# A change to a kernel

A Trainium2 kernel in Tile for eight cores. Each change is traced through the code before it is run; then its result is given, and at the end why.

## The inputs

From the reference program:

~~~python
kernel_name = 'mk_adj_preln_d2_adj_r2_1636cf'
~~~

The reference program's inputs, by name, type and shape, before any split over the cores:

~~~text
x: bfloat16 [4096, 128]
adj: bfloat16 [4096, 4096]
L0_gnn_embed: bfloat16 [128, 128]
L0_gnn_layer: bfloat16 [256, 128]
L0_gnn_embed_bias: bfloat16 [128]
L0_gnn_layer_bias: bfloat16 [128]
L1_gnn_weight: bfloat16 [128, 128]
L1_gnn_bias: bfloat16 [128]
~~~

## The kernel

This version passes the check below.

~~~python
import contextlib
import ml_dtypes
import numpy as np
import concourse.bass as bass
from concourse import mybir
F32 = mybir.dt.float32
BF16 = mybir.dt.bfloat16
U16 = mybir.dt.uint16
I32 = mybir.dt.int32
U32 = mybir.dt.uint32
AF = mybir.ActivationFunctionType
OP = mybir.AluOpType
AX = mybir.AxisListType
GROUPS = [list(range(8))]
LN_EPS = 1e-5
EPS = 1e-7
MAX_TANH = float(np.float32(1.0 - 1e-6))
MAX_TANH2 = float(np.float32(np.float64(np.float32(1.0 - 1e-6)) ** 2))
STEP = 640.0
BIG = 262144.0
SIGN = 32768.0
TINY = 1e-30
NEG_MIN = float(np.finfo(np.float32).min)
def input_shard_spec():
    c8 = ("core_a", "core_b", "hbm")
    return {"x": (c8, None), "adj": (c8, None)}
def bq(ap, n=128):
    return ap.unsqueeze(2).to_broadcast([128, 4, n])
def bf2(ap):
    return ap.unsqueeze(1).to_broadcast([128, 2, 4])
def bf(ap):
    return ap.unsqueeze(1).to_broadcast([128, 4, ap.shape[-1]])
def kernel(tc, ins, outs):
    nc = tc.nc
    V, S, G, T = nc.vector, nc.scalar, nc.gpsimd, nc.tensor
    x, adj = ins["x"], ins["adj"]
    out = outs[0]
    bf16 = ml_dtypes.bfloat16
    ident_np = np.eye(128, dtype=np.float32)
    tri_np = np.triu(np.full((128, 128), STEP, np.float32), 1) + BIG * ident_np
    const_d = nc.inline_tensor(np.concatenate([ident_np, tri_np], axis=1).astype(bf16), name="const_mats")
    p = np.arange(128)
    digit_np = np.where(p[:, None] // 16 == np.arange(8)[None, :], (p % 16 + 1)[:, None], 0)
    before_np = (p[:, None] < p[None, :]).astype(np.float32)
    limit_np = np.tile(np.repeat([32, 64, 96, 224, 384], 4), (128, 1))
    packed = np.stack([np.where(p < 96, 1, 3), np.where(p < 96, 2, 3), 4 + p // 32], axis=1)
    slot_np = (packed[:, :, None] == np.arange(8)).astype(np.float32).reshape(128, 24)
    const2_np = np.concatenate([digit_np, before_np, np.ones((128, 128)), limit_np, slot_np], axis=1)
    rows = [np.arange(1, 385), np.arange(129, 225), np.arange(1, 33), np.arange(1, 97), np.arange(33, 65)] + [np.arange(1, 33)] * 4
    count_np = np.concatenate(rows)
    count_d = nc.inline_tensor(np.tile(count_np, (128, 1)).astype(np.uint16), name="const_count")
    const2_d = nc.inline_tensor(const2_np.astype(np.float32).astype(bf16), name="const_rank")
    tab = nc.dram_tensor("pool_table", [4097, 128], BF16)
    with contextlib.ExitStack() as st:
        pool = st.enter_context(tc.sbuf_pool(name="sb", bufs=1))
        rot = st.enter_context(tc.sbuf_pool(name="rot", bufs=6))
        mkp = st.enter_context(tc.sbuf_pool(name="mkp", bufs=8))
        ps = st.enter_context(tc.psum_pool(name="ps", bufs=1))
        def sb(name, shape, dt=F32):
            return pool.tile(shape, dt, name=name)
        xs = sb("xs", [128, 4, 128], BF16)
        nc.sync.dma_start(out=xs[:], in_=x[:, :].rearrange("(p q) f -> p q f", q=4))
        cm = sb("cm", [128, 256], BF16)
        nc.scalar.dma_start(out=cm[:], in_=const_d[:, :])
        ident, tri = cm[:, 0:128], cm[:, 128:256]
        we = sb("we", [128, 128], BF16)
        nc.scalar.dma_start(out=we[:], in_=ins["L0_gnn_embed"][:, :])
        b1 = sb("b1", [128, 128], BF16)
        G.dma_start(out=b1[:], in_=ins["L0_gnn_embed_bias"][:].partition_broadcast(128))
        an = [pool.tile([128, 4, 512], BF16, tag=f"an{c}", name=f"an{c}") for c in range(8)]
        adjr = adj[:, :].rearrange("(p q) j -> p q j", q=4)
        for c in range(8):
            nc.sync.dma_start(out=an[c][:], in_=adjr[:, :, c * 512 : (c + 1) * 512])
        wl = sb("wl", [128, 2, 128], BF16)
        b2 = sb("b2", [128, 128], BF16)
        b3 = sb("b3", [128, 1], BF16)
        wg = sb("wg", [128, 128], BF16)
        cm2 = sb("cm2", [128, 308], BF16)
        digit, before, ones2 = cm2[:, 0:8], cm2[:, 8:136], cm2[:, 136:264]
        limit, slot = cm2[:, 264:284], cm2[:, 284:308]
        count = sb("count", [128, 768], U16)
        ones16 = sb("ones16", [128, 16], BF16)
        V.memset(ones16[:], 1.0)
        ones = ones16[:, 0:1]
        ex = sb("ex", [128, 4])
        V.memset(ex[:], -0.5)
        nbig = sb("nbig", [128, 1])
        V.memset(nbig[:], -(BIG - SIGN))
        nsign = sb("nsign", [128, 1])
        V.memset(nsign[:], -SIGN)
        epsc = sb("epsc", [128, 1])
        V.memset(epsc[:], LN_EPS)
        zrow = sb("zrow", [1, 128], BF16)
        V.memset(zrow[:], 0.0)
        accd = sb("accd", [128, 512], BF16)
        at = sb("at", [128, 32, 512], BF16)
        w16 = sb("w16", [128, 32, 512], U16)
        uid = [0]
        def sc(shape=(128, 4)):
            uid[0] += 1
            return pool.tile(list(shape), F32, name=f"sc{uid[0]}")
        def tt(in0, in1, op, shape=(128, 4)):
            o = sc(shape)
            V.tensor_tensor(out=o[:], in0=in0, in1=in1, op=op)
            return o
        def ts(in0, s1, op0, s2=None, op1=None):
            o = sc()
            if op1 is None:
                V.tensor_scalar(out=o[:], in0=in0, scalar1=s1, scalar2=None, op0=op0)
            else:
                V.tensor_scalar(out=o[:], in0=in0, scalar1=s1, scalar2=s2, op0=op0, op1=op1)
            return o
        def stt(in0, s, in1, op0, op1):
            o = sc()
            V.scalar_tensor_tensor(out=o[:], in0=in0, scalar=s, in1=in1, op0=op0, op1=op1)
            return o
        def rowstats(src, mv, q):
            st6 = sc((128, 6))
            V.bn_stats(out=st6[:], in_=src)
            V.bn_aggr(out=mv[:, q], in_=st6[:])
        def rowstats4(srcs, mv):
            st6 = sc((128, 4, 6))
            for q in range(4):
                V.bn_stats(out=st6[:, q], in_=srcs[q])
            for q in range(4):
                V.bn_aggr(out=mv[:, q], in_=st6[:, q])
        def gather(tags, name, srcs):
            dsts = [pool.tile([128, 8, 256], BF16, tag=tags[k], name=f"{name}_{k}") for k in range(2)]
            with tc.collective(replica_groups=GROUPS, shared_outs=[d[:] for d in dsts], sems=2) as cc:
                incs = [
                    cc.remote_dma_broadcast_einops(dsts[k][:], srcs[k][:].rearrange("p q f -> p (q f)"), remote_sem=cc.sems[k], repeat="R p f -> S p R f")
                    for k in range(2)
                ]
                for k in range(2):
                    cc.wait_inc(cc.sems[k], incs[k], acquire=[dsts[k][:]])
            return dsts
        half_tiles = [4 * r + q for half in range(2) for r in range(8) for q in (2 * half, 2 * half + 1)]
        def block(gs, t):
            r, q = divmod(t, 4)
            return gs[q // 2][:, r, (q % 2) * 128 : (q % 2 + 1) * 128]
        def bias_col(w, b, name):
            junk = pool.tile([128, 128], F32, tag="jk", name=name + "_j")
            col = sb(name + "_c", [128, 1])
            V.scalar_tensor_tensor(out=junk[:], in0=w, scalar=1.0, in1=b[:], op0=OP.mult, op1=OP.mult, accum_out=col[:])
            colb = sb(name + "_cb", [128, 1], BF16)
            V.tensor_copy(out=colb[:], in_=col[:])
            return colb
        def sumsq(b, name):
            junk = pool.tile([128, 128], F32, tag="jk", name=name + "_j")
            col = sb(name, [128, 1])
            V.scalar_tensor_tensor(out=junk[:], in0=b[:], scalar=1.0, in1=b[:], op0=OP.mult, op1=OP.mult, accum_out=col[:])
            colp = sb(name + "p", [128, 1])
            V.tensor_scalar(out=colp[:], in0=col[:], scalar1=1.0, scalar2=None, op0=OP.add)
            return col, colp
        def root(src, power):
            lg = sc()
            S.activation(lg[:], src, AF.Ln)
            res = []
            for pw in power:
                o = sc()
                S.activation(o[:], lg[:], AF.Exp, scale=pw)
                res.append(o)
            return res
        def decay(v):
            e = sc()
            S.activation(e[:], v, AF.Exp, scale=-2.0)
            return e
        def bias_cols(y2, y2p, name):
            a1 = sb(name, [128, 1])
            V.tensor_scalar(out=a1[:], in0=y2[:], scalar1=-2.0, scalar2=2.0, op0=OP.mult, op1=OP.add)
            return y2, y2p, a1
        def mob_pre(rgg, gb, cols):
            rg2 = stt(gb, 2.0, rgg[:], OP.mult, OP.mult)
            a0 = ts(rg2[:], cols[1][:], OP.add)
            a2 = ts(rg2[:], -1.0, OP.mult, cols[1][:], OP.add)
            return rg2, a0, a2
        def mob(E, rgg, pre, cols, norm=False):
            rg2, a0, a2 = pre
            y2, y2p, a1 = cols
            t = tt(a2[:], E[:], OP.mult)
            u = ts(E[:], -1.0, OP.mult, 1.0, OP.add)
            e1 = ts(E[:], 1.0, OP.add)
            dp = stt(t[:], a1[:], E[:], OP.add, OP.mult)
            ug2 = tt(u[:], rg2[:], OP.mult)
            ec = stt(e1[:], EPS, e1[:], OP.mult, OP.mult)
            D = tt(dp[:], a0[:], OP.add)
            if norm:
                z = stt(e1[:], y2[:], ug2[:], OP.mult, OP.add)
                uu = tt(u[:], u[:], OP.mult)
            else:
                zz = stt(e1[:], y2p[:], ug2[:], OP.mult, OP.add)
                ur = tt(u[:], rgg[:], OP.mult)
            dc = tt(D[:], ec[:], OP.max)
            if norm:
                qe = tt(z[:], e1[:], OP.mult)
            else:
                urz = tt(ur[:], zz[:], OP.mult)
            rd = sc()
            V.reciprocal(rd[:], dc[:])
            w2 = None
            if norm:
                qq = tt(qe[:], uu[:], OP.add)
                be = stt(E[:], 4.0, rd[:], OP.mult, OP.mult)
                r2 = tt(rd[:], rd[:], OP.mult)
                qd = tt(qq[:], D[:], OP.mult)
                zz = stt(e1[:], y2p[:], ug2[:], OP.mult, OP.add)
                w2 = tt(qd[:], r2[:], OP.mult)
                ur = tt(u[:], rgg[:], OP.mult)
                low = ts(w2[:], EPS * EPS, OP.max)
                clw = ts(w2[:], EPS * EPS, OP.max, MAX_TANH2, OP.min)
                urz = tt(ur[:], zz[:], OP.mult)
                w2 = (low, clw)
            else:
                be = stt(E[:], 4.0, rd[:], OP.mult, OP.mult)
            al = tt(urz[:], rd[:], OP.mult)
            return al, be, w2
        tr_count = [0]
        def at_tr(n, _=None):
            r, u = divmod(n, 2)
            tag = "tp" if tr_count[0] % 5 in (0, 3) else "xr"
            tr_count[0] += 1
            tpa = ps.tile([128, 1024], BF16, tag=tag, bufs=2 if tag == "tp" else 3, name="tpa")
            for v in range(2):
                for q in range(4):
                    src = an[r][:, q].rearrange("p (k s) -> p s k", s=4)[:, 2 * u + v]
                    T.transpose(tpa[:, v * 512 + q * 128 : v * 512 + (q + 1) * 128], src, ident)
            return tpa
        def at_ev(n, tpa, eng):
            dst = at[:, 2 * n : 2 * n + 2].rearrange("p t i -> p (t i)")
            if eng == "a":
                S.copy(dst, tpa[:])
            else:
                V.tensor_copy(out=dst, in_=tpa[:])
        smc = ps.tile([128, 256], F32, tag="sm", bufs=1, name="smc")
        cnt = smc[:, 16:144].rearrange("p (q t) -> p q t", q=4)
        mks = {}
        def mask(r):
            mk = mkp.tile([128, 4, 512], BF16, name="mk")
            V.tensor_scalar(
                out=mk[:].rearrange("p t i -> p (t i)"),
                in0=at[:, 4 * r : 4 * r + 4].rearrange("p t i -> p (t i)"),
                scalar1=0.0, scalar2=None, op0=OP.not_equal,
            )
            mks[r] = mk
        xrs = {}
        def rank_mm(t, tag="xr"):
            mk = mks[t // 4]
            xr = ps.tile([128, 512], F32, tag=tag, bufs=3 if tag == "xr" else 1, name="xr")
            T.matmul(xr[:], lhsT=tri, rhs=mk[:, t % 4], start=True, stop=True)
            for q in range(4):
                n = min(16, 32 - t)
                T.matmul(cnt[:, q, t : t + n], lhsT=mk[:, t % 4, q * 128 : (q + 1) * 128], rhs=ones16[:, 0:n], start=True, stop=True)
            xrs[t] = xr
        def rank_ev(t, eng):
            xr = xrs.pop(t)
            if eng == "a":
                S.activation(w16[:, t], xr[:], AF.Relu, bias=nbig[:])
            else:
                V.tensor_scalar(out=w16[:, t], in0=xr[:], scalar1=BIG - SIGN, scalar2=0.0, op0=OP.subtract, op1=OP.max)
        m1 = {}
        def first_mask(r, eng=None, lo=0, hi=4):
            if r not in m1:
                m1[r] = pool.tile([128, 4, 512], BF16, tag=f"an{r}", name=f"m1_{r}")
            src, dst = w16[:, 4 * r : 4 * r + 4], m1[r][:]
            if eng is S:
                for v in range(lo, hi, 2):
                    sq = pool.tile([128, 1024], BF16, tag="t1", name="sq")
                    S.activation(sq[:].rearrange("p (t i) -> p t i", t=2), src[:, v : v + 2], AF.Square, bias=nsign[:])
                    S.activation(dst[:, v : v + 2], sq[:].rearrange("p (t i) -> p t i", t=2), AF.Relu, bias=1.0, scale=-1.0)
            elif eng is None:
                V.tensor_scalar(
                    out=dst[:, lo:hi].rearrange("p t i -> p (t i)"), in0=src[:, lo:hi].rearrange("p t i -> p (t i)"),
                    scalar1=SIGN, scalar2=None, op0=OP.is_equal,
                )
            else:
                for v in range(lo, hi):
                    eng.tensor_scalar(out=dst[:, v], in0=src[:, v], scalar1=SIGN, scalar2=None, op0=OP.is_equal)
        cds_ps = []
        def codes(t):
            if not cds_ps:
                for k in range(2):
                    cds_ps.append(ps.tile([128, 2, 256], F32, tag="tp", bufs=2, name=f"cd{k}"))
            r, qj = divmod(t, 4)
            for q in range(4):
                n = min(32, 8 * (8 - r))
                dst = cds_ps[q // 2][:, q % 2].rearrange("p (o s) -> p o s", s=4)[:, 8 * r : 8 * r + n, qj]
                T.matmul(dst, lhsT=w16[:, t, q * 128 : (q + 1) * 128].bitcast(BF16), rhs=cm2[:, 0:n], start=True, stop=True)
        queue = list(range(32))
        order = []
        def fill_mm(k=1, tag="xr"):
            for _ in range(k):
                if queue:
                    t = queue.pop(0)
                    rank_mm(t, tag)
                    order.append(t)
        pending_codes = []
        def fill_ev(eng):
            if order:
                t = order.pop(0)
                rank_ev(t, eng)
                pending_codes.append(t)
        def fill_codes(keep=2):
            while len(pending_codes) > keep:
                codes(pending_codes.pop(0))
        PE, ACT, DVE = mybir.EngineType.PE, mybir.EngineType.Activation, mybir.EngineType.DVE
        with tc.manual_schedule(engines={PE, ACT, DVE, mybir.EngineType.Pool}):
            S.preload_act_table_set("natural_log_exp_and_others")
            h = sb("h", [128, 4, 128], BF16)
            sqj = sb("sqj", [128, 4, 128])
            mv, s2u, gg, rs, rs2 = sc((128, 4, 2)), sc(), sc(), sc(), sc()
            rowstats4([xs[:, q] for q in range(4)], mv)
            for q in range(4):
                V.tensor_scalar(out=h[:, q], in0=xs[:, q], scalar1=mv[:, q, 0:1], scalar2=0.0, op0=OP.subtract, op1=OP.max)
                S.activation(sqj[:, q], h[:, q], AF.Square, accum_out=s2u[:, q : q + 1])
            vpe = ts(mv[:, :, 1], LN_EPS, OP.add)
            G.tensor_tensor(out=rs[:], in0=vpe[:], in1=ex[:], op=OP.pow)
            tp = ps.tile([128, 512], BF16, tag="acc", bufs=1, name="tp")
            for q in range(4):
                T.transpose(tp[:, q * 128 : (q + 1) * 128], h[:, q], ident)
            hT = pool.tile([128, 512], BF16, tag="hT", name="hT")
            V.tensor_copy(out=hT[:], in_=tp[:])
            V.reciprocal(rs2[:], vpe[:])
            junk = ps.tile([128, 512], F32, tag="acc", bufs=1, name="junk")
            def keep_warm(k):
                for _ in range(k):
                    T.matmul(junk[:, 0:256], lhsT=ident, rhs=cm[:, 0:256], start=True, stop=True)
            g = ps.tile([128, 4, 128], F32, tag="w", bufs=1, name="g")
            for q in range(4):
                T.matmul(g[:, q], lhsT=hT[:, q * 128 : (q + 1) * 128], rhs=we[:], start=True, stop=True)
            ta0 = at_tr(0)
            ta1 = at_tr(1)
            s2h = tt(s2u[:], rs2[:], OP.mult)
            lo = ts(s2h[:], EPS * EPS, OP.max)
            cl = ts(s2h[:], EPS * EPS, OP.max, MAX_TANH2, OP.min)
            l1, l2 = sc(), sc()
            (rn,) = root(lo[:], (-0.5,))
            S.activation(l2[:], cl[:], AF.Ln, bias=1.0, scale=-1.0)
            n = stt(rn[:], 1.0 / MAX_TANH, cl[:], OP.max, OP.mult)
            for q in range(4):
                S.activation(sqj[:, q], g[:, q], AF.Square, accum_out=gg[:, q : q + 1])
                if q == 1:
                    S.activation(l1[:], n[:], AF.Ln, bias=1.0)
            eb = bias_col(we[:], b1, "eb")
            ycols = bias_cols(*sumsq(b1, "y1"), "y1a")
            for q in range(4):
                T.matmul(smc[:, q : q + 1], lhsT=hT[:, q * 128 : (q + 1) * 128], rhs=eb[:], start=True, stop=True)
            ta2 = at_tr(2)
            keep_warm(3)
            ggc = ts(gg[:], TINY, OP.max)
            rtg, rgg = root(ggc[:], (0.5, -0.5))
            kr = tt(rn[:], rs[:], OP.mult)
            ta = stt(l2[:], -0.5, l1[:], OP.mult, OP.add)
            tk = tt(ta[:], kr[:], OP.mult)
            ta3 = at_tr(3)
            keep_warm(3)
            nv = tt(tk[:], rtg[:], OP.mult)
            eg = decay(nv[:])
            at_ev(0, ta0, "a")
            at_ev(1, ta1, "a")
            pre = mob_pre(rgg, smc[:, 0:4], ycols)
            ta4 = at_tr(4)
            keep_warm(8)
            ta5 = at_tr(5)
            keep_warm(8)
            ta6 = at_tr(6)
            keep_warm(8)
            al, be, (low, clw) = mob(eg, rgg, pre, ycols, norm=True)
            l1w, l2w = sc(), sc()
            t1 = pool.tile([128, 4, 128], F32, tag="t1", name="t1")
            t2 = pool.tile([128, 4, 128], F32, tag="t2", name="t2")
            lgw, rnw = sc(), sc()
            for q in (0, 1):
                S.activation(t2[:, q], b1[:], AF.Copy, scale=be[:, q : q + 1])
            S.activation(lgw[:], low[:], AF.Ln)
            S.activation(l2w[:], clw[:], AF.Ln, bias=1.0, scale=-1.0)
            S.activation(rnw[:], lgw[:], AF.Exp, scale=-0.5)
            for q in (2, 3):
                S.activation(t2[:, q], b1[:], AF.Copy, scale=be[:, q : q + 1])
            for q in range(4):
                V.scalar_tensor_tensor(out=t1[:, q], in0=g[:, q], scalar=al[:, q : q + 1], in1=t2[:, q], op0=OP.mult, op1=OP.add)
                if q == 1:
                    nw = stt(rnw[:], 1.0 / MAX_TANH, clw[:], OP.max, OP.mult)
            S.activation(l1w[:], nw[:], AF.Ln, bias=1.0)
            tw = stt(l2w[:], -0.5, l1w[:], OP.mult, OP.add)
            rl = tt(rnw[:], tw[:], OP.mult)
            v0 = [pool.tile([128, 2, 128], BF16, tag=f"v0_{k}", name=f"v0_{k}") for k in range(2)]
            for q in range(4):
                if q % 2:
                    S.activation(v0[q // 2][:, q % 2], t1[:, q], AF.Copy, scale=rl[:, q : q + 1])
                else:
                    V.tensor_scalar(out=v0[q // 2][:, q % 2], in0=t1[:, q], scalar1=rl[:, q : q + 1], scalar2=None, op0=OP.mult)
            g0 = gather(("ga0", "ga1"), "g0", v0)
            G.dma_start(out=wl[:], in_=ins["L0_gnn_layer"][:, :].rearrange("(c k) f -> k c f", c=2))
            G.dma_start(out=b2[:], in_=ins["L0_gnn_layer_bias"][:].partition_broadcast(128))
            G.dma_start(out=b3[:], in_=ins["L1_gnn_bias"][:].unsqueeze(1))
            G.dma_start(out=cm2[:], in_=const2_d[:, :])
            G.dma_start(out=wg[:], in_=ins["L1_gnn_weight"][:, :])
            G.dma_start(out=count[:], in_=count_d[:, :])
            G.dma_start(out=tab[0:1, :], in_=zrow[:])
            mt = ps.tile([128, 512], F32, tag="acc", bufs=1, name="mt")
            ahead = [2, 3, 4, 5, 6]
            tas = dict(zip(ahead, (ta2, ta3, ta4, ta5, ta6)))
            waiting = [8, 10, 7, 12, 9, 14, 11, 13, 15]
            steps = ahead + waiting
            for k, n in enumerate(steps[:10]):
                at_ev(n, tas.pop(n), "a" if k % 5 in (1, 3) else "v")
                if waiting:
                    m = waiting.pop(0)
                    tas[m] = at_tr(m)
            hq1 = sb("hq1", [128, 4, 128])
            ss1 = sc()
            rest = steps[10:]
            for k, t in enumerate(half_tiles):
                T.matmul(mt[:], lhsT=block(g0, t), rhs=at[:, t], start=(k == 0), stop=(k == 31))
                if k in (1, 4, 7, 10) and rest:
                    n = rest.pop(0)
                    at_ev(n, tas.pop(n), "a" if len(rest) % 2 else "v")
                if k == 12:
                    l1b = bias_col(wl[:, 0], b2, "l1b")
                    l2b = bias_col(wl[:, 1], b2, "l2b")
                    zcols = bias_cols(*sumsq(b2, "y2"), "y2a")
                    for r in range(8):
                        mask(r)
                if k == 14:
                    for q in range(4):
                        T.matmul(smc[:, 4 + q : 5 + q], lhsT=hT[:, q * 128 : (q + 1) * 128], rhs=l1b[:], start=True, stop=True)
                    hq1p = ps.tile([128, 4, 128], F32, tag="w", bufs=1, name="hq1p")
                    for q in range(4):
                        T.matmul(hq1p[:, q], lhsT=hT[:, q * 128 : (q + 1) * 128], rhs=wl[:, 0], start=True, stop=True)
                    for q in range(4):
                        S.activation(hq1[:, q], hq1p[:, q], AF.Copy, scale=rs[:, q : q + 1])
                if k in (16, 18, 20, 22, 24, 26):
                    fill_mm()
                    fill_ev("a")
            fill_mm(2)
            gl1 = tt(smc[:, 4:8], rs[:], OP.mult)
            mT = pool.tile([128, 512], BF16, tag="mT", name="mT")
            msq = pool.tile([128, 512], BF16, tag="msq", name="msq")
            S.activation(msq[:], mt[:], AF.Square)
            S.copy(mT[:], mt[:])
            junk = ps.tile([128, 512], F32, tag="acc", bufs=1, name="junk2")
            fill_ev("a")
            for q in range(4):
                T.matmul(smc[:, 8 + q : 9 + q], lhsT=msq[:, q * 128 : (q + 1) * 128], rhs=ones, start=True, stop=True)
            mc = ts(smc[:, 8:12], TINY, OP.max)
            fill_ev("v")
            rootm, rm = root(mc[:], (0.5, -0.5))
            mq = ps.tile([128, 4, 128], F32, tag="w", bufs=1, name="mq")
            for q in range(4):
                T.matmul(mq[:, q], lhsT=mT[:, q * 128 : (q + 1) * 128], rhs=wl[:, 1], start=True, stop=True)
            for q in range(4):
                T.matmul(smc[:, 12 + q : 13 + q], lhsT=mT[:, q * 128 : (q + 1) * 128], rhs=l2b[:], start=True, stop=True)
            gbm = sc()
            V.tensor_copy(out=gbm[:], in_=smc[:, 12:16])
            fill_mm(3)
            keep_warm(4)
            em = decay(rootm[:])
            fill_ev("a")
            fill_mm(1)
            keep_warm(4)
            fill_ev("a")
            fill_mm(1)
            keep_warm(9)
            t1 = pool.tile([128, 4, 128], F32, tag="t1", name="t1b")
            t2 = pool.tile([128, 4, 128], F32, tag="t2", name="t2b")
            qv = sb("qv", [128, 4, 128])
            gg2 = sc()
            def qvec(q):
                V.scalar_tensor_tensor(out=qv[:, q], in0=mq[:, q], scalar=ram[:, q : q + 1], in1=hq1[:, q], op0=OP.mult, op1=OP.add)
            e1m = ts(em[:], 1.0, OP.add)
            um = ts(em[:], -1.0, OP.mult, 1.0, OP.add)
            rem = sc()
            V.reciprocal(rem[:], e1m[:])
            urm = tt(um[:], rm[:], OP.mult)
            thm = tt(um[:], rem[:], OP.mult)
            ram = tt(urm[:], rem[:], OP.mult)
            th2 = tt(thm[:], thm[:], OP.mult)
            qvec(0)
            nc2 = tt(th2[:], s2h[:], OP.add)
            gb2 = tt(gbm[:], ram[:], OP.mult)
            loc = ts(nc2[:], EPS * EPS, OP.max)
            clc = ts(nc2[:], EPS * EPS, OP.max, MAX_TANH2, OP.min)
            l1c, l2c, lgc, rnc = sc(), sc(), sc(), sc()
            S.activation(lgc[:], loc[:], AF.Ln)
            S.activation(l2c[:], clc[:], AF.Ln, bias=1.0, scale=-1.0)
            S.activation(rnc[:], lgc[:], AF.Exp, scale=-0.5)
            qvec(1)
            qvec(2)
            for q in (0, 1):
                S.activation(t2[:, q], qv[:, q], AF.Square, accum_out=gg2[:, q : q + 1])
            ncl = stt(rnc[:], 1.0 / MAX_TANH, clc[:], OP.max, OP.mult)
            S.activation(l1c[:], ncl[:], AF.Ln, bias=1.0)
            fill_ev("a")
            qvec(3)
            for q in (2, 3):
                V.scalar_tensor_tensor(out=t1[:, q], in0=qv[:, q], scalar=1.0, in1=qv[:, q], op0=OP.mult, op1=OP.mult, accum_out=gg2[:, q : q + 1])
            tcn = stt(l2c[:], -0.5, l1c[:], OP.mult, OP.add)
            ggq = ts(gg2[:], TINY, OP.max)
            rtq, rgq = root(ggq[:], (0.5, -0.5))
            tkc = tt(tcn[:], rnc[:], OP.mult)
            gb2 = tt(gb2[:], gl1[:], OP.add)
            nv2 = tt(tkc[:], rtq[:], OP.mult)
            eq = decay(nv2[:])
            pre2 = mob_pre(rgq, gb2[:], zcols)
            alz, bez, _ = mob(eq, rgq, pre2, zcols)
            for k in range(10):
                fill_mm()
                fill_ev("a")
                if k >= 2:
                    fill_codes(len(pending_codes) - 2)
            x1 = sb("x1", [128, 4, 128])
            h1 = [pool.tile([128, 2, 128], BF16, tag=f"v0_{k}", name=f"h1_{k}") for k in range(2)]
            mv1 = sc((128, 4, 2))
            G.tensor_scalar(out=t1[:, 3], in0=b2[:], scalar1=bez[:, 3:4], scalar2=None, op0=OP.mult)
            G.tensor_tensor(out=t1[:, 3], in0=t1[:, 3], in1=xs[:, 3], op=OP.add)
            for q in range(3):
                V.scalar_tensor_tensor(out=t1[:, q], in0=b2[:], scalar=bez[:, q : q + 1], in1=xs[:, q], op0=OP.mult, op1=OP.add)
            for q in range(4):
                V.scalar_tensor_tensor(out=x1[:, q], in0=qv[:, q], scalar=alz[:, q : q + 1], in1=t1[:, q], op0=OP.mult, op1=OP.add)
            rowstats4([x1[:, q] for q in range(4)], mv1)
            lg1, rs1 = sc(), sc()
            S.activation(lg1[:], mv1[:, :, 1], AF.Ln, bias=epsc[:])
            S.activation(rs1[:], lg1[:], AF.Exp, scale=-0.5)
            for q in (0, 2):
                V.tensor_scalar(out=t1[:, q], in0=x1[:, q], scalar1=mv1[:, q, 0:1], scalar2=0.0, op0=OP.subtract, op1=OP.max)
            nmr = stt(mv1[:, :, 0], -1.0, rs1[:], OP.mult, OP.mult)
            for q in (0, 2):
                V.tensor_scalar(out=h1[q // 2][:, q % 2], in0=t1[:, q], scalar1=rs1[:, q : q + 1], scalar2=None, op0=OP.mult)
                S.activation(h1[q // 2][:, q % 2 + 1], x1[:, q + 1], AF.Relu, bias=nmr[:, q + 1 : q + 2], scale=rs1[:, q + 1 : q + 2])
            g1 = gather(("gb0", "gb1"), "g1", h1)
            k = 0
            while queue or order:
                fill_mm()
                fill_ev("v" if k % 2 else "a")
                k += 1
                if queue:
                    fill_codes()
            ut = ps.tile([128, 512], F32, tag="acc", bufs=1, name="ut")
            for k, t in enumerate(half_tiles):
                T.matmul(ut[:], lhsT=block(g1, t), rhs=at[:, t], start=(k == 0), stop=(k == 31))
                if k in (3, 5, 7):
                    fill_codes((7 - k) // 2)
            cds = pool.tile([128, 4, 256], F32, tag="cds", name="cds")
            S.activation(cds[:, 0:2], cds_ps[0][:], AF.Copy, scale=-(2.0**122))
            S.activation(cds[:, 2:4], cds_ps[1][:], AF.Copy, scale=-(2.0**122))
            cmx = sb("cmx", [128, 4, 32])
            V.tensor_copy(out=cmx[:], in_=cnt)
            some = sb("some", [128, 4, 32])
            for r in (4, 5):
                first_mask(r, G)
            deg, nonempty = sc(), sc()
            mx1 = sc((128, 1))
            V.tensor_scalar(out=some[:], in0=cmx[:], scalar1=1.0, scalar2=None, op0=OP.min)
            V.tensor_reduce(out=deg[:], in_=cmx[:], axis=AX.X, op=OP.add)
            V.tensor_reduce(out=nonempty[:], in_=some[:], axis=AX.X, op=OP.add)
            V.tensor_reduce(out=mx1[:], in_=cmx[:], axis=AX.XY, op=OP.max)
            b3f = sb("b3f", [128, 1])
            V.tensor_copy(out=b3f[:], in_=b3[:])
            degb = ts(deg[:], 0.0, OP.is_equal, NEG_MIN, OP.mult)
            for r in range(4):
                first_mask(r)
            x1d = sb("x1d", [128, 4, 128])
            G.tensor_tensor(out=x1d[:], in0=x1[:], in1=bq(degb[:]), op=OP.add)
            mx8 = sb("mx8", [128, 32])
            ix8 = sb("ix8", [128, 32], U32)
            for q in range(4):
                V.max(out=mx8[:, q * 8 : q * 8 + 8], in_=cds[:, q])
            for q in range(4):
                V.max_index(out=ix8[:, q * 8 : q * 8 + 8], in_max=mx8[:, q * 8 : q * 8 + 8], in_values=cds[:, q])
            mi = sb("mi", [128, 32], I32)
            V.tensor_copy(out=mi[:], in_=mx8[:])
            ix3 = sb("ix3", [128, 32], U32)
            V.tensor_scalar(out=ix3[:], in0=ix8[:], scalar1=3, scalar2=None, op0=OP.bitwise_and)
            base = sb("base", [128, 32])
            V.tensor_scalar(out=base[:], in0=ix8[:], scalar1=16.0, scalar2=-3.0, op0=OP.mult, op1=OP.add)
            dg = sb("dg", [128, 5, 32], I32)
            for k in range(5):
                V.tensor_scalar(out=dg[:, k], in0=mi[:], scalar1=5 * k, scalar2=31, op0=OP.logical_shift_right, op1=OP.bitwise_and)
            V.scalar_tensor_tensor(out=base[:], in0=ix3[:], scalar=-15.0, in1=base[:], op0=OP.mult, op1=OP.add)
            cand = sb("cand", [128, 5, 32])
            V.scalar_tensor_tensor(out=cand[:], in0=dg[:], scalar=4.0, in1=base[:].unsqueeze(1).to_broadcast([128, 5, 32]), op0=OP.mult, op1=OP.add)
            V.scalar_tensor_tensor(out=cand[:], in0=dg[:], scalar=0.0, in1=cand[:], op0=OP.is_gt, op1=OP.mult)
            J = sb("J", [128, 4, 8])
            for q in range(4):
                V.max(out=J[:, q], in_=cand[:, :, q * 8 : q * 8 + 8])
            has = sb("has", [128, 4, 8])
            V.tensor_scalar(out=has[:], in0=J[:], scalar1=0.0, scalar2=None, op0=OP.is_gt)
            ind = sb("ind", [128, 5, 4], BF16)
            V.tensor_copy(out=ind[:, 0], in_=has[:, :, 4])
            for k in range(4):
                V.tensor_tensor(out=ind[:, k + 1], in0=has[:, :, 3 - k], in1=has[:, :, 4 - k], op=OP.subtract)
            jh = sb("jh", [128, 4, 2, 8], BF16)
            V.tensor_copy(out=jh[:, :, 0], in_=J[:])
            V.tensor_tensor(out=jh[:, :, 1], in0=J[:], in1=jh[:, :, 0], op=OP.subtract)
            pos = smc[:, 144:164]
            indf = ind[:].rearrange("p c q -> p (c q)")
            T.matmul(pos, lhsT=before, rhs=indf, start=True, stop=False)
            for k in range(19):
                T.matmul(smc[:, 145 + k : 164], lhsT=ones2, rhs=indf[:, k : k + 1].to_broadcast([128, 19 - k]), start=False, stop=(k == 18))
            later = tt(deg[:], nonempty[:], OP.subtract)
            found = sc()
            V.tensor_reduce(out=found[:], in_=has[:], axis=AX.X, op=OP.add)
            pp = sc((128, 20))
            V.scalar_tensor_tensor(out=pp[:], in0=pos, scalar=1.0, in1=indf, op0=OP.add, op1=OP.mult)
            pe = sc()
            V.tensor_reduce(out=pe[:], in_=pp[:].rearrange("p (c q) -> p q c", c=5), axis=AX.X, op=OP.add)
            X = sb("X", [128, 4, 768], BF16)
            for q in range(4):
                V.tensor_scalar(out=X[:, q], in0=count[:], scalar1=pe[:, q : q + 1], scalar2=None, op0=OP.is_equal)
            fl = sb("fl", [128, 29])
            V.tensor_tensor(out=fl[:, 9:29], in0=pp[:], in1=limit, op=OP.is_gt)
            V.tensor_tensor(out=fl[:, 0:4], in0=found[:], in1=later[:], op=OP.not_equal)
            V.tensor_scalar(out=fl[:, 4:8], in0=mx8[:].rearrange("p (q k) -> p q k", q=4)[:, :, 0], scalar1=float(2**24), scalar2=None, op0=OP.is_ge)
            V.tensor_scalar(out=fl[:, 8:9], in0=mx1[:], scalar1=6.0, scalar2=None, op0=OP.is_gt)
            f1b = sb("f1b", [128, 1], BF16)
            V.tensor_reduce(out=f1b[:], in_=fl[:], axis=AX.X, op=OP.max)
            first_mask(6)
            uT = pool.tile([128, 512], BF16, tag="mT", name="uT")
            pT = pool.tile([128, 512], BF16, tag="msq", name="pT")
            pr = [sb(f"pr{k}", [128, 256], BF16) for k in range(2)]
            prw = pool.tile([128, 512], BF16, tag="hT", name="prw")
            zps, pts = [], []
            for hf in range(2):
                hs = slice(hf * 256, (hf + 1) * 256)
                S.copy(uT[:, hs], ut[:, hs])
                zp = ps.tile([128, 256], F32, tag="w" if hf == 0 else "xr", bufs=1 if hf == 0 else 3, name="zp")
                T.matmul(zp[:], lhsT=wg[:], rhs=uT[:, hs], start=True, stop=True)
                zps.append(zp)
            for hf in range(2):
                hs = slice(hf * 256, (hf + 1) * 256)
                S.activation(pT[:, hs], zps[hf][:], AF.Relu, bias=b3f[:])
                pt = ps.tile([128, 256], BF16, tag="xr", bufs=3, name="pt")
                for q in range(2):
                    T.transpose(pt[:, q * 128 : (q + 1) * 128], pT[:, hf * 256 + q * 128 : hf * 256 + (q + 1) * 128], ident)
                pts.append(pt)
            for hf in range(2):
                S.copy(pr[hf][:], pts[hf][:])
            for hf in range(2):
                S.copy(prw[:, hf * 256 : (hf + 1) * 256], pr[hf][:])
            table = tab[1:4097, :].rearrange("(R p q) f -> p R (q f)", R=8, q=4)
            g2 = [pool.tile([128, 8, 256], BF16, tag=f"ga{k}", name=f"g2_{k}") for k in range(2)]
            with tc.collective(replica_groups=GROUPS, shared_outs=[g2[0][:], table, g2[1][:]], sems=3) as cc:
                incs = []
                for dst, src, sem in ((g2[0][:], pr[0][:], 0), (table, prw[:], 1), (g2[1][:], pr[1][:], 2)):
                    incs.append(cc.remote_dma_broadcast_einops(dst, src, remote_sem=cc.sems[sem], repeat="R p f -> S p R f"))
                for dst, sem in ((g2[0][:], 0), (table, 1), (g2[1][:], 2)):
                    cc.wait_inc(cc.sems[sem], incs[sem], acquire=[dst])
            junk = ps.tile([128, 512], F32, tag="acc", bufs=1, name="junk3")
            keep_warm(5)
            XT = sb("XT", [128, 3, 512], BF16)
            xtp = [ps.tile([128, 512], BF16, tag="xr", bufs=3, name="xtp") for _ in range(3)]
            for q in range(4):
                for e in range(3):
                    T.transpose(xtp[e][:, q * 128 : (q + 1) * 128], X[:, q, e * 128 : (e + 1) * 128], ident)
            for e in range(3):
                S.copy(XT[:, e], xtp[e][:])
            pk = ps.tile([128, 6, 16], F32, tag="w", bufs=1, name="pk")
            for e in range(6):
                for q in range(4):
                    T.matmul(pk[:, e], lhsT=X[:, q, e * 128 : (e + 1) * 128], rhs=jh[:, q].rearrange("p a k -> p (a k)"), start=(q == 0), stop=(q == 3))
            T.matmul(smc[:, 244:245], lhsT=ones2, rhs=f1b[:], start=True, stop=True)
            keep_warm(5)
            first_mask(7)
            jcs = sc((128, 6, 16))
            V.tensor_copy(out=jcs[:], in_=pk[:])
            okb = sc((128, 1))
            V.tensor_scalar(out=okb[:], in0=smc[:, 244:245], scalar1=0.0, scalar2=None, op0=OP.is_equal)
            V.tensor_tensor(out=jcs[:, :, 0:8], in0=jcs[:, :, 0:8], in1=jcs[:, :, 8:16], op=OP.add)
            idxc = sb("idxc", [128, 3, 2], I32)
            idxp = sb("idxp", [128, 3], I32)
            jsel = sc((128, 3, 8))
            jsum = sc((128, 3))
            V.scalar_tensor_tensor(out=jsel[:], in0=jcs[:, 3:6, 0:8], scalar=okb[:], in1=slot.rearrange("p (a k) -> p a k", a=3), op0=OP.mult, op1=OP.mult)
            V.tensor_reduce(out=jsum[:], in_=jsel[:], axis=AX.X, op=OP.add)
            V.tensor_copy(out=idxp[:], in_=jsum[:])
            V.tensor_scalar(out=idxc[:], in0=jcs[:, 0:3, 0:2], scalar1=okb[:], scalar2=None, op0=OP.mult)
            nok = sc((128, 1))
            V.tensor_scalar(out=nok[:], in0=okb[:], scalar1=-1.0, scalar2=1.0, op0=OP.mult, op1=OP.add)
            mx1b = sb("mx1b", [128, 1], BF16)
            V.tensor_tensor(out=mx1b[:], in0=mx1[:], in1=nok[:], op=OP.mult)
            def fetch(name, idx):
                dst = sb(name, [128, 128], BF16)
                G.indirect_dma_start(out=dst[:], out_offset=None, in_=tab[:, :], in_offset=bass.IndirectOffsetOnAxis(ap=idx, axis=0))
                return dst
            def first_mm(t, tag, bufs):
                w = ps.tile([128, 512], F32, tag=tag, bufs=bufs, name="pw")
                r, q = divmod(t, 4)
                T.matmul(w[:], lhsT=g2[q // 2][:, r, (q % 2) * 128 : (q % 2 + 1) * 128], rhs=m1[r][:, q], start=True, stop=True)
                return w
            def pool_max(a, b, n):
                a, b = a[0:n].bitcast(U16), b[0:n].bitcast(U16)
                G.tensor_tensor(out=a, in0=a, in1=b, op=OP.max)
            todo = list(half_tiles)
            gpm = sb("gpm", [128, 64], BF16)
            gpm4 = sb("gpm4", [128, 32], BF16)
            f7 = fetch("f7", idxp[:, 2:3])
            f5 = fetch("f5", idxp[:, 0:1])
            f6 = fetch("f6", idxp[:, 1:2])
            f0 = fetch("f0", idxc[:, 0, 0:1])
            f4 = fetch("f4", idxc[:, 0, 1:2])
            f1 = fetch("f1", idxc[:, 1, 0:1])
            f2 = fetch("f2", idxc[:, 2, 0:1])
            pairs = {}
            def vmax(o, i):
                V.tensor_tensor(out=o, in0=i, in1=o, op=OP.max)
            def pair(n):
                pairs[n] = rot.tile([128, 1024], BF16, tag="cp", name="cp")
                for v in range(2):
                    w = first_mm(todo.pop(0), "xr", 3)
                    S.copy(pairs[n][:, v * 512 : (v + 1) * 512], w[:])
            def single(first=False):
                w = first_mm(todo.pop(0), "tp", 2)
                if first:
                    V.tensor_copy(out=accd[:], in_=w[:])
                else:
                    vmax(accd[:], w[:])
            def fold(n):
                vmax(pairs[1][:], pairs[n][:])
            pair(1)
            single(True)
            single()
            pair(2)
            pair(3)
            fold(2)
            single()
            pair(4)
            fold(3)
            mxt = ps.tile([1, 128], BF16, tag="acc", bufs=1, name="mxt")
            T.transpose(mxt[:], mx1b[:], ident)
            mxi = sb("mxi", [1, 1], I32)
            V.tensor_reduce(out=mxi[:], in_=mxt[:], axis=AX.X, op=OP.max)
            single()
            pair(5)
            fold(4)
            single()
            pair(6)
            fold(5)
            single()
            pair(7)
            fold(6)
            single()
            pair(8)
            fold(7)
            pair(9)
            single()
            fold(8)
            gpt = ps.tile([128, 3, 128], BF16, tag="acc", bufs=1, name="gpt")
            for e, src in enumerate((f7, f5, f6)):
                T.transpose(gpt[:, e], src[:], ident)
            V.tensor_copy(out=gpm[:].rearrange("f (a e) -> f a e", a=2), in_=gpt[:, 1:3, 96:128])
            V.tensor_reduce(out=gpm4[:], in_=gpt[:, 0].rearrange("f (s e) -> f e s", s=4), axis=AX.X, op=OP.max)
            pair(10)
            pool_max(pairs[9], pairs[10], 128)
            V.tensor_tensor(out=gpm[:, 0:32], in0=gpm[:, 0:32], in1=gpm4[:], op=OP.max)
            pair(11)
            gpb = ps.tile([64, 128], BF16, tag="acc", bufs=1, name="gpb")
            T.transpose(gpb[:], gpm[:], ident)
            V.tensor_tensor(out=f0[0:64], in0=gpb[:], in1=f0[0:64], op=OP.max)
            pool_max(f0, f6, 96)
            pool_max(f0, f4, 128)
            pool_max(f1, f5, 96)
            pair(12)
            low, high = pairs[1][:, 0:512], pairs[1][:, 512:1024]
            fold(11)
            vmax(accd[:], pairs[12][:, 0:512])
            vmax(low, high)
            vmax(accd[:], pairs[12][:, 512:1024])
            vmax(low, pairs[9][:, 0:512])
            vmax(accd[:], pairs[9][:, 512:1024])
            et = ps.tile([128, 512], F32, tag="w", bufs=1, name="et")
            for e, src in enumerate((f0, f1, f2)):
                T.matmul(et[:], lhsT=src[:], rhs=XT[:, e], start=(e == 0), stop=(e == 2))
            for src in (low, et):
                for hf in range(2):
                    hs = slice(hf * 256, (hf + 1) * 256)
                    vmax(accd[:, hs], src[:, hs])
        thr = sb("thr", [128, 1])
        V.memset(thr[:], SIGN + STEP)
        nmax = nc.values_load(mxi[0:1, 0:1], min_val=0, max_val=128)
        with tc.If(nmax > 1):
            with tc.For_i(1, nmax, 1):
                for t in range(32):
                    mr = rot.tile([128, 512], BF16, tag="cp", name="mr")
                    V.tensor_scalar(out=mr[:], in0=w16[:, t], scalar1=thr[:], scalar2=None, op0=OP.is_equal)
                    w = ps.tile([128, 512], F32, tag="xr", bufs=3, name="pw2")
                    T.matmul(w[:], lhsT=block(g2, t), rhs=mr[:], start=True, stop=True)
                    V.tensor_tensor(out=accd[:], in0=w[:], in1=accd[:], op=OP.max)
                V.tensor_scalar(out=thr[:], in0=thr[:], scalar1=STEP, scalar2=None, op0=OP.add)
        outr = out[:, :].rearrange("(r p q) f -> p r q f", r=8, q=4)
        ogs = []
        os_ = []
        for hf in range(2):
            fp = ps.tile([128, 2, 128], BF16, tag="tp", bufs=2, name="fp")
            for q in range(2):
                T.transpose(fp[:, q], accd[:, (2 * hf + q) * 128 : (2 * hf + q + 1) * 128], ident)
            o = sb(f"o{hf}", [128, 2, 128], BF16)
            V.tensor_tensor(out=o[:], in0=fp[:], in1=x1d[:, 2 * hf : 2 * hf + 2], op=OP.add)
            os_.append(o)
            ogs.append(pool.tile([128, 8, 256], BF16, tag=("gb0", "gb1")[hf], name=f"og{hf}"))
        with tc.collective(replica_groups=GROUPS, shared_outs=[ogs[0][:], ogs[1][:]], sems=2) as cc:
            incs = [
                cc.remote_dma_broadcast_einops(ogs[k][:], os_[k][:].rearrange("p q f -> p (q f)"), remote_sem=cc.sems[k], repeat="R p f -> S p R f")
                for k in range(2)
            ]
            for k in range(2):
                cc.wait_inc(cc.sems[k], incs[k], acquire=[ogs[k][:]])
        for hf in range(2):
            nc.sync.dma_start(out=outr[:, :, 2 * hf : 2 * hf + 2], in_=ogs[hf][:].rearrange("p r (q f) -> p r q f", q=2))
~~~

## The check

Each version is built for the chip and then run in the instruction-level simulator with its race detector on. The run must end, and the outputs must be finite and agree with the reference within bounds. A version can fail by a data race, a semaphore race, a deadlock, NaN or inf, wrong values, a read of memory that it has not written, or a refusal by the build. The simulator fills memory that was never written with NaN and refuses most reads of bytes that still belong to an earlier tile. Tile gives a tile its slot at its first write; tiles of one tag take their slots in the order in which the code first writes them, while other ready work may be reordered; a deadlock over slots is found when the kernel is built. The race detector takes semaphore waits and drains, with what follows from them, as order. Queue order serves between TensorE's matmuls and transposes, except in the row-tile case below; on another engine it does not order a compute instruction's write after an earlier compute instruction's read, whatever the distance. It also counts as data races, when nothing orders them, two engines on one PSUM bank and 32-partition quadrant, reads included; two matmuls from different row tiles of one tiling mode into one bank and quadrant; and two Pool instructions in which different Q7 cores both read or both write the same 16 partitions, the cores being counted from each operand's start partition. A wait on an engine's compute instruction covers its earlier compute instructions. Most reads of SBUF or PSUM bytes last written under another tensor's name are refused, padding included.

## Change 1, to the kernel above

~~~diff
--- before.py
+++ after.py
@@ -742,24 +742,37 @@
             pair(8)
             fold(7)
             pair(9)
-            single()
-            fold(8)
             gpt = ps.tile([128, 3, 128], BF16, tag="acc", bufs=1, name="gpt")
             for e, src in enumerate((f7, f5, f6)):
                 T.transpose(gpt[:, e], src[:], ident)
             V.tensor_copy(out=gpm[:].rearrange("f (a e) -> f a e", a=2), in_=gpt[:, 1:3, 96:128])
             V.tensor_reduce(out=gpm4[:], in_=gpt[:, 0].rearrange("f (s e) -> f e s", s=4), axis=AX.X, op=OP.max)
+            single()
+            V.tensor_tensor(out=gpm[:, 0:32], in0=gpm[:, 0:32], in1=gpm4[:], op=OP.max)
+            fold(8)
+        thr = sb("thr", [128, 1])
+        V.memset(thr[:], SIGN + STEP)
+        nmax = nc.values_load(mxi[0:1, 0:1], min_val=0, max_val=128)
+        with tc.If(nmax > 1):
+            with tc.For_i(1, nmax, 1):
+                for t in range(32):
+                    mr = rot.tile([128, 512], BF16, tag="cp", name="mr")
+                    V.tensor_scalar(out=mr[:], in0=w16[:, t], scalar1=thr[:], scalar2=None, op0=OP.is_equal)
+                    w = ps.tile([128, 512], F32, tag="xr", bufs=3, name="pw2")
+                    T.matmul(w[:], lhsT=block(g2, t), rhs=mr[:], start=True, stop=True)
+                    V.tensor_tensor(out=accd[:], in0=w[:], in1=accd[:], op=OP.max)
+                V.tensor_scalar(out=thr[:], in0=thr[:], scalar1=STEP, scalar2=None, op0=OP.add)
+        with tc.manual_schedule(engines={PE, ACT, DVE, mybir.EngineType.Pool}):
             pair(10)
             pool_max(pairs[9], pairs[10], 128)
-            V.tensor_tensor(out=gpm[:, 0:32], in0=gpm[:, 0:32], in1=gpm4[:], op=OP.max)
             pair(11)
+            pair(12)
             gpb = ps.tile([64, 128], BF16, tag="acc", bufs=1, name="gpb")
             T.transpose(gpb[:], gpm[:], ident)
             V.tensor_tensor(out=f0[0:64], in0=gpb[:], in1=f0[0:64], op=OP.max)
             pool_max(f0, f6, 96)
             pool_max(f0, f4, 128)
             pool_max(f1, f5, 96)
-            pair(12)
             low, high = pairs[1][:, 0:512], pairs[1][:, 512:1024]
             fold(11)
             vmax(accd[:], pairs[12][:, 0:512])
@@ -774,18 +787,6 @@
                 for hf in range(2):
                     hs = slice(hf * 256, (hf + 1) * 256)
                     vmax(accd[:, hs], src[:, hs])
-        thr = sb("thr", [128, 1])
-        V.memset(thr[:], SIGN + STEP)
-        nmax = nc.values_load(mxi[0:1, 0:1], min_val=0, max_val=128)
-        with tc.If(nmax > 1):
-            with tc.For_i(1, nmax, 1):
-                for t in range(32):
-                    mr = rot.tile([128, 512], BF16, tag="cp", name="mr")
-                    V.tensor_scalar(out=mr[:], in0=w16[:, t], scalar1=thr[:], scalar2=None, op0=OP.is_equal)
-                    w = ps.tile([128, 512], F32, tag="xr", bufs=3, name="pw2")
-                    T.matmul(w[:], lhsT=block(g2, t), rhs=mr[:], start=True, stop=True)
-                    V.tensor_tensor(out=accd[:], in0=w[:], in1=accd[:], op=OP.max)
-                V.tensor_scalar(out=thr[:], in0=thr[:], scalar1=STEP, scalar2=None, op0=OP.add)
         outr = out[:, :].rearrange("(r p q) f -> p r q f", r=8, q=4)
         ogs = []
         os_ = []
~~~

### Trace

1. Hunks in order.
   - After `pair(9)`: `single()` and `fold(8)` move below the `gpt` transposes and the two `gpm`/`gpm4` reads. The `gpm[:, 0:32]` maximum moves up between them (tags `tp`, `acc`, `cp`).
   - The first `manual_schedule` region now ends there. `thr`, `values_load`, the If and the For_i follow, touching `cp`, `xr`, `accd`, `w16`, `g2` and `mxi`.
   - A second `manual_schedule` region opens for `pair(10)` and the rest. `pair(12)` moves ahead of `gpb`.
   - The old loop after the region is removed.

2. Count of `todo`. `half_tiles` has 32 entries. Twelve pairs take 24 and the singles take 8: one `single(True)` plus seven plain, the last still after `pair(9)`. No single or pair is lost. The loop never pops `todo`, because it uses `t` and `block(g2, t)` itself.

3. Slots of `cp`, bufs=6. Does the loop overwrite a pair that is read later?
   - At the If, pairs 2 to 8 have had their last read in `fold(2)` to `fold(8)`. Pairs 1 and 9 are read later by `low, high = pairs[1]...`, `pool_max(pairs[9], pairs[10], 128)` and the last vmax calls, so both hold slots through the loop.
   - That leaves 4 slots for `mr`. Trip t=0 takes one, t=4 waits for the matmul of an earlier `mr`, and t=31 does likewise. Each `mr` is released by its own matmul, so the ring advances.
   - Strict rotation over 6 would put `pair(7)` on the slot of `pairs[1]`, which is live to the end even before the change. The slots therefore come from whichever are free.
   - After the loop, pairs 1, 9, 10, 11 and 12 need at most 5 of 6, even with `pair(12)` earlier.

4. PSUM. The banks are `tp` 2, `xr` 3, `w` 1, `acc` 1 and `sm` 1, which is 8, unchanged.
   - `xr`: the two `w` tiles of `pair(9)` are released by S copies before the loop's `pw2` needs them all. After the loop, `pair(10)` takes them again once the V maximum has read them.
   - `acc`: `mxt` ends with the `mxi` reduce, `gpt` with the `gpm4` reduce, and `gpb` is written after the loop. At no point does a waiter hold what its releaser needs.

5. Does moving `gpt` ahead of `single()` close a cycle? PE waits there for f7, f5 and f6, fetched by G from `idxp`, which V wrote long before. V's next instruction is the `gpm` copy, which needs only those transposes. `single()` then needs a `tp` slot, freed by V's earlier vmax. Every wait points backwards in the queues.

6. Bytes of `gpm`. The `gpm` copy writes all 64 columns, the reduce writes `gpm4`, and the maximum follows `single()`. These are V reads of V writes, for which, by the Trainium skill's VectorE page, the DRAIN is no visibility fence. They are ordinary tile accesses, so Tile emits the waits. `T.transpose(gpb[:], gpm[:], ident)` still comes after the maximum.

7. `accd` and `thr`. `single(True)` writes `accd` before the loop reads it. The loop's `V.tensor_tensor(out=accd[:], ...op=OP.max)` commutes with the later vmax calls, so an earlier position gives the same maximum. `thr` is memset just before its use, and `mxi` is written after the `mxt` transpose, well ahead of `values_load`. Trips 1, middle and nmax-1 compare `w16` with SIGN+640, then one STEP more each time. `w16` and `g2` have no writer in between.

8. Transfers open across the branch. f0, f4, f1 and f2 are fetched before the If but first read after it, whereas formerly all were read before it. Could the back edge clear a semaphore still being counted? The back edge drains, passes an all-engine barrier and resets loop semaphores; how outside semaphores are held is builder detail not printed. The destinations are separate `sb` tiles and Tile places every wait on them, so nothing printed gives an unordered clear. With no flag set, `nok` is 0, `mxi` is 0 and the body is skipped.

9. The tail. `pool_max(f0, f6, 96)` follows the V write of `f0[0:64]`. `pairs[12]` is written by S before its vmax. `low` and `et` read live tiles. V's second operand lies in SBUF wherever `gpb`, `w` or `et` is in PSUM. No new operand shape appears, and the output transposes still follow the last vmax of `accd`.

10. Weighing. No wrong value, unwritten read or slot cycle follows from the lines. The riskiest new access is the read of `pairs[1]` and `pairs[9]` after `mr` has used the same tag. Their later reads close it by keeping their slots held. The remaining doubt is the fetches in flight across the If and the second manual region. The forecast is a pass.

Verdict before the run: it passes the check (chance of passing: 72 in 100).

### Result

The version deadlocked.

~~~text
concourse.bass_interp.DeadlockException: Deadlock detected!
Tile mr_1587 (needed by I-1574, BassTileConditionalBlock from kernel.py::756) is waiting for a slot of tag 'cp' of pool 'rot' (bufs=6); only 2 of that tag's slots are held (by cp_1452, cp_1539), but this control-flow block can't start until as many are free as its body uses.
If the tiles on a line above must be live at the same time, raise bufs= for their tag or give some of them another tag.
Core 0, ins I-1752, InstMatmult from kernel.py::688 deadlocked waiting for instruction I-1745, InstMatmult from kernel.py::762 to start in instruction I-1752
Core 0, ins I-1753, InstTensorCopy from kernel.py::710 deadlocked waiting for instruction I-1752, InstMatmult from kernel.py::688 to complete in instruction I-1753
Core 0, ins I-1753, InstTensorCopy from kernel.py::710 deadlocked waiting for instruction I-1745, InstMatmult from kernel.py::762 to start in instruction I-1753
Core 0, ins I-1753, InstTensorCopy from kernel.py::710 deadlocked waiting for instruction I-1743, InstTensorScalarPtr from kernel.py::760 to start in instruction I-1753
Core 0, ins I-1755, InstMatmult from kernel.py::688 deadlocked waiting for instruction I-1752, InstMatmult from kernel.py::688 to start in instruction I-1755
Core 0, ins I-1756, InstTensorCopy from kernel.py::710 deadlocked waiting for instruction I-1755, InstMatmult from kernel.py::688 to complete in instruction I-1756
Core 0, ins I-1756, InstTensorCopy from kernel.py::710 deadlocked waiting for instruction I-1743, InstTensorScalarPtr from kernel.py::760 to start in instruction I-1756
Core 0, ins I-1756, InstTensorCopy from kernel.py::710 deadlocked waiting for instruction I-1753, InstTensorCopy from kernel.py::710 to start in instruction I-1756
Core 0, ins I-1757, InstTensorTensor from kernel.py::692 deadlocked waiting for in
~~~

## Trying a fix

The message says that the block from line 756, `tc.If(nmax > 1)`, cannot start until as many `cp` slots are free as its body uses. The body writes 32 `mr` tiles, so it likely claims all `bufs=6`. Two are held, by cp_1452 and cp_1539: likely `pairs[1]` and `pairs[9]`, the only pairs still read after the loop. Four are free, and the holders are released only behind the block. Lines 688 and 710, likely the matmul and copy of `pair(10)`, wait for the block's 760 and 762; the last line is cut. Moving the loop above `pair(10)` set this off. The repair here is to keep `mr` off `cp`. Tags `mT` and `msq` hold dead tiles of the same shape, `uT` and `pT`, so they need no more SBUF, unlike a raised `bufs` or a new tag.

~~~diff
--- before.py
+++ after.py
@@ -757,5 +757,5 @@
             with tc.For_i(1, nmax, 1):
                 for t in range(32):
-                    mr = rot.tile([128, 512], BF16, tag="cp", name="mr")
+                    mr = pool.tile([128, 512], BF16, tag=("mT", "msq")[t % 2], name="mr")
                     V.tensor_scalar(out=mr[:], in0=w16[:, t], scalar1=thr[:], scalar2=None, op0=OP.is_equal)
                     w = ps.tile([128, 512], F32, tag="xr", bufs=3, name="pw2")
~~~

The block now asks for `mT`, `msq` and three `xr` slots. `uT` and `pT` were last read by the `zp` matmuls and `pt` transposes, and every earlier `xr` tile has been copied out, so all are free. Within the body each `mr` waits only for the matmul two tiles back. Later pairs need at most five of six `cp` slots. SBUF does not grow. What remains is a hidden fault from the fetches in flight across the branch or from the second manual region, which is less likely. Chance of passing: 82 in 100.

The patched version was refused by the build.

~~~text
(TensorTensor: I-1757)Source Kernel "test_kernel:timed_kernel"File "kernel.py",line 692 [ERROR] [NCC_EBIR039] Integer operation max with dtype uint16 not supported on Pool engine - This operation/dtype combination is not supported on Pool engine. Bitwise ops (and, or, xor, not) are only supported on DVE for 32-bit integers. abs_value_int is a unary op and not valid for TensorTensor.
~~~

### A second try, on top of the first

The first fault is gone: the block gets its slots, and no deadlock is reported. A fault that it hid now shows. The build refuses I-1757, the TensorTensor of line 692, with NCC_EBIR039: integer `max` on uint16 is not supported on the Pool engine. That is the `G.tensor_tensor` of `pool_max`, whose operands are bitcast to `U16`. The same call passed before the change; what the change altered for it is that all four calls now come behind the If and the loop, so the refusal is likely tied to that place. The repair tried here supplies a supported maximum. All operands are bfloat16 bits from Relu outputs, zero rows or masked sums of them, none negative, so the bfloat16 maximum is the same. VectorE already runs it in `vmax`, hence that engine for all four.

~~~diff
--- before.py
+++ after.py
@@ -689,6 +689,5 @@
                 return w
             def pool_max(a, b, n):
-                a, b = a[0:n].bitcast(U16), b[0:n].bitcast(U16)
-                G.tensor_tensor(out=a, in0=a, in1=b, op=OP.max)
+                V.tensor_tensor(out=a[0:n], in0=b[0:n], in1=a[0:n], op=OP.max)
             todo = list(half_tiles)
             gpm = sb("gpm", [128, 64], BF16)
~~~

No uint16 maximum is left on Pool, and the new form is that of `vmax`: bfloat16, both inputs in SBUF from partition 0. VectorE waits for the copies of `pair(10)`, which wait for PE and for no later VectorE work, so no cycle forms; Tile orders the in-place writes of `f0` and `f1` before the `et` matmuls. No space is added. The doubt left is another fault behind the branch that the refusal hid, such as the transfers still in flight there. Chance of passing: 85 in 100.

The patched version passed the check.

The run confirms both patches together: the slot wait and the refusal are gone, though the patched version was not run on a chip. The first hunk was run alone: the deadlock was no longer reported, and the build then refused the Pool maximum. The second was not run without the first. Why the build refuses a call that the kernel before the change carries and passes with is not shown. The patch cures both faults and keeps the loop early and `pair(12)` ahead of `gpb`. It gives up Pool's share: all four `pool_max` calls now run on VectorE. No other place needs mending.

## Why change 1 failed

The rule comes from the message: for a tag whose tiles in the body are all first written there, like `cp` here, a control-flow block needs as many slots free before it starts as its body uses. In the earlier kernel the loop stood after every use of `pairs`, so no `cp` slot was held at its entry.

The second message comes from the build: it refuses a TensorTensor maximum in uint16 on Pool. The kernel before the change has the same four calls and passes, so the printed runs do not show when the refusal applies. Bfloat16 on VectorE avoids that combination wherever the call stands.

On a chip. The build stops while the instructions are being ordered, so no program exists and nothing reaches a chip.

The trace in hindsight. Step 3 went wrong. It found the right holders, "Pairs 1 and 9 are read later", and the right count, "That leaves 4 slots for `mr`". It then let the body rotate through them: "so the ring advances". That treats the If body as straight-line code taking slots one by one, whereas Tile schedules it as a discrete unit.

Step 4's "At no point does a waiter hold what its releaser needs" was tested on PSUM tags alone. Step 5's backward waits covered the queues, not the block's entry condition. Step 10's "No wrong value, unwritten read or slot cycle follows from the lines" is false in its last part. The later reads of `pairs[1]` and `pairs[9]` do protect their bytes from `mr`, as the step says, but the same held slots keep the block from starting.

Step 9 looked at operand shapes and places in the tail, but not at engine and dtype, on which the second message turned. Step 8's doubt about fetches across the If played no part in either message, and the patched version passes with f0, f4, f1 and f2 still fetched before the If and first read after it.

To carry over. When a Tile If or loop moves up between a tile's write and its later read, count, for each tag whose tiles in the body are all first written there, the slots that the body uses, at most `bufs`, and check that as many can be free at entry. A tile of the same tag whose last access has to run behind the block cannot release its slot first.
